# A change to a kernel

A Trainium2 kernel in Tile for eight cores. Each change is traced through the code before it is run; then its result is given, and at the end why.

## The inputs

From the reference program:

~~~python
kernel_name = 'mk_xattn_seq_d1_seqx_r2_4a6faf'
~~~

The reference program's inputs, by name, type and shape, before any split over the cores:

~~~text
x: bfloat16 [2, 2048, 512]
ctx_1024: bfloat16 [2, 77, 512]
L0_xattn_enc_in_w: bfloat16 [1536, 512]
L0_xattn_enc_in_b: bfloat16 [1536]
L0_xattn_enc_out_w: bfloat16 [512, 512]
L0_xattn_enc_out_b: bfloat16 [512]
L0_xattn_enc_ff1_w: bfloat16 [2048, 512]
L0_xattn_enc_ff1_b: bfloat16 [2048]
L0_xattn_enc_ff2_w: bfloat16 [512, 2048]
L0_xattn_enc_ff2_b: bfloat16 [512]
L0_xattn_enc_n1_s: bfloat16 [512]
L0_xattn_enc_n1_b: bfloat16 [512]
L0_xattn_enc_n2_s: bfloat16 [512]
L0_xattn_enc_n2_b: bfloat16 [512]
L0_xattn_enc_rel: bfloat16 [256, 16]
L0_xattn_dec_sa_in_w: bfloat16 [1536, 512]
L0_xattn_dec_sa_in_b: bfloat16 [1536]
L0_xattn_dec_sa_out_w: bfloat16 [512, 512]
L0_xattn_dec_sa_out_b: bfloat16 [512]
L0_xattn_dec_ca_in_w: bfloat16 [1536, 512]
L0_xattn_dec_ca_in_b: bfloat16 [1536]
L0_xattn_dec_ca_out_w: bfloat16 [512, 512]
L0_xattn_dec_ca_out_b: bfloat16 [512]
L0_xattn_dec_ff1_w: bfloat16 [2048, 512]
L0_xattn_dec_ff1_b: bfloat16 [2048]
L0_xattn_dec_ff2_w: bfloat16 [512, 2048]
L0_xattn_dec_ff2_b: bfloat16 [512]
L0_xattn_dec_n1_s: bfloat16 [512]
L0_xattn_dec_n1_b: bfloat16 [512]
L0_xattn_dec_n2_s: bfloat16 [512]
L0_xattn_dec_n2_b: bfloat16 [512]
L0_xattn_dec_n3_s: bfloat16 [512]
L0_xattn_dec_n3_b: bfloat16 [512]
L0_xattn_dec_rel_self: bfloat16 [256, 16]
L0_xattn_dec_rel_cross: bfloat16 [256, 16]
~~~

## The kernel

This version passes the check below. Parts that the changes do not touch are left out, as marked.

~~~python
import concourse.bass as bass
import concourse.tile as tile
from concourse import mybir
from concourse.masks import make_identity
BF = mybir.dt.bfloat16
F32 = mybir.dt.float32
AF = mybir.ActivationFunctionType
ALU = mybir.AluOpType
GROUPS = [list(range(8))]
D, H, T, NCTX = 512, 16, 2048, 77
EPS = 1e-6
SCALE = 32.0 ** -0.5
PRE = "L0_xattn_"
# ... lines 14 to 22 left out
def kernel(tc, ins, outs):
    with (
# ... lines 25 to 27 left out
        tc.tile_pool(name="dram", bufs=1, space=bass.MemoryType.DRAM) as dp,
# ... lines 29 to 31 left out
def _emit(tc, ins, outs, cp, wp, pp, dp):
    nc = tc.nc
    W = {k[len(PRE):]: v for k, v in ins.items() if k.startswith(PRE)}
    x, ctx, out = ins["x"], ins["ctx_1024"], outs[0]
    mm, act, dve, pool = nc.tensor.matmul, nc.scalar, nc.vector, nc.gpsimd
    psp = nc.sync.partition_id()
    pga = nc.gpsimd.partition_id()
    def ct(name, shape, dt=BF):
        return cp.tile(shape, dt, name=name)
    def wt(name, shape, dt=BF, bufs=None):
        return wp.tile(shape, dt, name=name, tag=name, bufs=bufs)
    epg = tc.sbuf_pool(name="enc", bufs=1)
    ep = epg.__enter__()
    late = {}
    def et(name, shape, dt=BF, bufs=None, tag=None):
        return ep.tile(shape, dt, name=name, tag=tag or name, bufs=bufs)
    def qt(name, shape, dt=BF, bufs=2):
        return late["p"].tile(shape, dt, name=name, tag=name, bufs=bufs)
    def pm(name="m"):
        return pp.tile([128, 512], F32, name=name, tag="m", bufs=2)
    def pmb(name="mb"):
        return pp.tile([128, 1024], BF, name=name, tag="m", bufs=2)
    ident = ct("ident", [128, 128])
    make_identity(nc, ident[:])
    anti = ct("anti", [128, 128])
    pool.memset(anti[:], 0.0)
    pool.affine_select(
        out=anti[:], in_=anti[:], compare_op=ALU.not_equal, fill=1.0, base=-127, pattern=[[1, 128]], channel_multiplier=1
    )
    ones = ct("ones", [128, 32])
    dve.memset(ones[:], 1.0)
    mhalf = ct("mhalf", [128, 8], F32)
    dve.memset(mhalf[:], -0.5)
    smr = ct("smr", [128, 9], F32)
    sml = ct("sml", [128, 16], F32)
    dve.memset(smr[:], 0.0)
    dve.memset(sml[:], 0.0)
    xs = []
    xflat = x[:, :, :].rearrange("b t d -> (b t) d")
    vraw = [ct(f"vraw{k}", [128, 128]) for k in range(2)]
    vTf = [ct(f"vTf{k}", [128, 128], F32) for k in range(2)]
    vTb = [ct(f"vTb{k}", [128, 128]) for k in range(2)]
    for k in range(2):
        dve.memset(vraw[k][:], 0.0)
    ncol = [0, 0]
    col = {}
    def vec(eng, name, src, n, k=1):
        c0 = ncol[k]
        ncol[k] += n
        col[name] = (k, c0)
        eng.dma_start(out=vraw[k][c0:c0 + n, 0:src.shape[-1]], in_=src)
    def rows(ap):
        return ap.rearrange("(c p) -> c p", p=128)
    def load_x(j):
        t = et("xs", [128, 4, D], BF, 3)
        xs.append(t)
        src = xflat[bass.ds((psp % 2) * T + 512 * j, 512), :].rearrange("(t p) d -> p t d", p=128)
        if j == 0:
            for t0 in range(0, 4, 2):
                nc.sync.dma_start(out=t[:, t0:t0 + 2, :], in_=src[:, t0:t0 + 2, :])
        else:
            nc.sync.dma_start(out=t[:], in_=src)
    relr = et("relr", [128, 2, 96])
    dve.memset(relr[:], 0.0)
    nc.scalar.dma_start(out=relr[:, :, 0:2], in_=W["enc_rel"][:, :].rearrange("(u p) h -> p u h", p=128))
    nc.scalar.dma_start(out=relr[:, :, 64:80], in_=W["dec_rel_cross"][:, :].rearrange("(u p) h -> p u h", p=128))
    nc.sync.dma_start(
        out=relr[:, :, 32:36],
        in_=W["dec_rel_self"][:, :].rearrange("(u p) h -> p u h", p=128)[:, :, bass.ds((psp // 2) * 4, 4)],
    )
    load_x(0)
    vec(nc.scalar, "n1s", rows(W["dec_n1_s"][:]), 4, 0)
    vec(nc.scalar, "n1b", rows(W["dec_n1_b"][:]), 4, 0)
    act.preload_act_table_set("natural_log_exp_and_others")
    vec(nc.sync, "sab", W["dec_sa_in_b"][:].rearrange("(t r) -> t r", t=3)[:, bass.ds((psp // 2) * 128, 128)], 3, 0)
    wsn = et("wsn", [128, 3, D])
    nc.sync.dma_start(
        out=wsn[:],
        in_=W["dec_sa_in_w"][:, :].rearrange("(t r) d -> r t d", t=3)[bass.ds((psp // 2) * 128, 128)],
    )
    bvb = ct("bvb", [128, 128])
    nc.sync.dma_start(
        out=bvb[:], in_=W["dec_sa_in_b"][bass.ds((psp // 2) * 128 + 1024, 128)].partition_broadcast(128)
    )
# ... lines 116 to 128 stand in the diff
            ("en1s", "enc_n1_s"), ("en1b", "enc_n1_b"), ("en2s", "enc_n2_s"), ("en2b", "enc_n2_b"),
            ("n2s", "dec_n2_s"), ("n2b", "dec_n2_b"), ("n3s", "dec_n3_s"), ("n3b", "dec_n3_b"),
        ):
            vec(nc.gpsimd, nm, rows(W[src][:]), 4)
        vec(nc.gpsimd, "ef1b", rows(W["enc_ff1_b"][:]), 2)
# ... lines 134 to 139 stand in the diff
        return t
    def tr_load(name, src, mk=ct):
        r, c = src.shape
        t = mk(name, [128, c // 128, r])
        nc.sync.dma_start_transpose(out=t[:], in_=src)
        return t
    def vec_transpose(k):
        ps = pmb()
        nc.tensor.transpose(ps[:, 0:128], vraw[k][:], ident[:])
        dve.tensor_copy(vTf[k][:], ps[:, 0:128])
        dve.tensor_copy(vTb[k][:], ps[:, 0:128])
    def V(name, c=0, n=1):
        k, c0 = col[name]
        return vTf[k][:, c0 + c:c0 + c + n]
    def Vb(name, c=0, n=1):
        k, c0 = col[name]
        return vTb[k][:, c0 + c:c0 + c + n]
    def ln_stats(srcs, name, bufs=None, fast=False):
        n = len(srcs)
        p = srcs[0].shape[0]
        mv = wt(name + "mv", [128, n, 2], F32, bufs)
        for i, s in enumerate(srcs):
            st = wt(name + "st", [128, 6], F32, bufs)
            dve.bn_stats(out=st[0:p, :], in_=s)
            dve.bn_aggr(out=mv[0:p, i, :], in_=st[0:p, :])
        rs = wt(name + "rs", [128, n], F32, bufs)
        ve = wt(name + "ve", [128, n], F32, bufs)
        dve.tensor_scalar(ve[0:p, :], mv[0:p, :, 1], EPS, None, ALU.add)
        if fast:
            act.activation(ve[0:p, :], ve[0:p, :], AF.Ln)
            act.activation(rs[0:p, :], ve[0:p, :], AF.Exp, scale=-0.5)
        else:
            pool.tensor_tensor(rs[0:p, :], ve[0:p, :], mhalf[0:p, 0:n], ALU.pow)
        return mv, rs
    def ln_apply(dst, src, mv, rs, i):
        p = src.shape[0]
        dve.tensor_scalar(dst, src, mv[0:p, i, 0:1], rs[0:p, i:i + 1], ALU.subtract, ALU.mult)
    wsr = et("wsr", [128, 4, 384])
    wsf = ct("wsf", [128, 4, 384])
# ... lines 179 to 198 stand in the diff
        dve.tensor_tensor(svb[:], ps[:, 0:128], bvb[:], ALU.add)
    qT = ct("qT", [128, T])
    kT = ct("kT", [128, T])
# ... lines 202 to 216 stand in the diff
            for c2 in range(2):
                c = 2 * cc + c2
                for t in range(4):
# ... lines 220 to 239 stand in the diff
                mm(
                    ps[:, t * 128:(t + 1) * 128], lhsT=xT[:, c, t * 128:(t + 1) * 128], rhs=wsf[:, c, 256:384],
                    start=c == 0, stop=c == 3,
                )
        dve.tensor_tensor(
            vS[:, 4 * j:4 * j + 4, :], ps[:].rearrange("p (a b) -> p a b", a=4),
            svb[:].unsqueeze(1).to_broadcast([128, 4, 128]), ALU.add,
        )
        yield
    LU, LS = 608, 384
    uD = dp.tile([96, LU], BF, name="uD")
    sD = dp.tile([32, LS], BF, name="sD")
    Tself = ct("Tself", [128, 4, 256])
    Tenc = ct("Tenc", [NCTX, 2, NCTX])
    Tcr = ct("Tcr", [NCTX, H, 64])
    def flip(dst, src):
        p, n = src.shape
        ps = pm()
        mm(ps[0:p, 0:n], lhsT=anti[0:p, 128 - p:128], rhs=src, start=True, stop=True)
        dve.tensor_copy(dst, ps[0:p, 0:n])
    U = et("U", [96, LU])
    ssb = et("ssb", [32, LS])
    dve.memset(ssb[:, 0:127], 0.0)
    dve.memset(ssb[:, 255:LS], 1.0)
    dve.memset(U[:], 1.0)
    fs = et("fs", [128, 4, 256], BF)
    fe = et("fe", [NCTX, 2, NCTX], BF)
    fc = et("fc", [NCTX, H, 64], BF)
    emb = et("emb", [96, 256], F32)
    nf = ct("nf", [96, 1], F32)
    def rel_tables():
        ps = pmb()
        for u in range(2):
            nc.tensor.transpose(ps[0:96, u * 128:(u + 1) * 128], relr[:, u, :], ident[:])
        dve.tensor_copy(emb[:], ps[0:96, 0:256])
        dve.tensor_scalar(nf[:], emb[:, 127:128], -1.0, None, ALU.mult)
        ex = et("ex", [96, 256], BF)
# ... lines 277 to 285 stand in the diff
        dve.tensor_copy(U[64:96, 77:204], ex[64:96, 1:128])
        e = emb[0:32, 1:77]
# ... lines 288 to 293 stand in the diff
    def other_dmas():
        nc.sync.dma_start(out=uD[:], in_=U[:])
        a = uD[:]
        nc.sync.dma_start(out=fe[:], in_=bass.AP(a.tensor, a.offset, [[1, NCTX], [LU, 2], [1, NCTX]]))
        nc.sync.dma_start(out=fc[:], in_=bass.AP(a.tensor, a.offset + 64 * LU + psp * 64, [[1, NCTX], [LU, H], [1, 64]]))
    def other_flips():
        flip(Tenc[:].rearrange("p a b -> p (a b)"), fe[:].rearrange("p a b -> p (a b)"))
        for hp in range(2):
            flip(Tcr[:, 8 * hp:8 * hp + 8, :].rearrange("p a b -> p (a b)"), fc[:, 8 * hp:8 * hp + 8, :].rearrange("p a b -> p (a b)"))
        rg = et("rg", [96, 256], F32)
        rh = et("rh", [96, 256], F32)
        dve.tensor_scalar(rg[:], emb[:], nf[:, 0:1], -35.0, ALU.add, ALU.max)
        dve.tensor_scalar(rh[:], emb[:], nf[:, 0:1], 35.0, ALU.add, ALU.min)
        dve.tensor_tensor(rg[:], rg[:], rh[:], ALU.not_equal)
        dve.tensor_reduce(smr[0:96, 8:9], rg[:], axis=mybir.AxisListType.X, op=ALU.max)
        dve.tensor_scalar(smr[0:96, 8:9], smr[0:96, 8:9], 1e30, None, ALU.mult)
# ... lines 310 to 316 stand in the diff
            for hh in range(2):
                h = 2 * pr + hh
                mm(
                    S[:, hh, qs:512], lhsT=kT[32 * h:32 * h + 32, i * 128:(i + 1) * 128],
                    rhs=qT[32 * h:32 * h + 32, 512 * j + qs:512 * (j + 1)], start=True, stop=True,
                    tile_position=(32 * h, 0),
# ... lines 323 to 336 stand in the diff
        if i == 0:
            acc["O"] = pp.tile([128, 512], F32, name="O", tag="O")
            acc["D"] = pp.tile([128, 512], F32, name="Dn", tag="Dn")
        O, Dn = acc["O"], acc["D"]
        for h in range(4):
            mm(
                O[32 * h:32 * h + 32, qs:512], lhsT=vS[:, i, 32 * h:32 * h + 32], rhs=P2[h // 2][:, h % 2, qs:512],
                start=i == 0, stop=i == last, tile_position=(0, 32 * h),
            )
        for h in range(4):
            mm(
                Dn[32 * h:32 * h + 32, qs:512], lhsT=ones[:], rhs=P2[h // 2][:, h % 2, qs:512],
# ... lines 349 to 363 stand in the diff
            inc = cc.remote_dma_broadcast_einops(dst, src, remote_sem=recv, **kw)
            cc.wait_inc(recv, inc, acquire=[dst])
    NB = 2 * NCTX
    kcT = ct("kcT", [128, 4, 2, NCTX])
    vc = ct("vc", [NCTX, 2, D])
    def affine_T(src_bf, sname, bname, dst):
        for cc in range(2):
            ps = pmb()
            for c2 in range(2):
                for b in range(2):
                    o0 = c2 * 512 + b * NCTX
                    c = 2 * cc + c2
                    tgt = ps[:, c2 * 512 + b * 78:c2 * 512 + b * 78 + NCTX]
                    nc.tensor.transpose(tgt, src_bf[:, b, c * 128:(c + 1) * 128], ident[0:NCTX, 0:NCTX])
            for c2 in range(2):
                c = 2 * cc + c2
                sv = ps[:, c2 * 512:c2 * 512 + 156].rearrange("p (b k) -> p b k", b=2)[:, :, 0:NCTX]
                dv = dst[:, c, :].rearrange("p (b k) -> p b k", b=2)
                if sname is None:
                    dve.tensor_copy(dv, sv)
                else:
# ... lines 385 to 396 stand in the diff
            for c2 in range(2):
                for t in range(3):
                    c = 2 * cc + c2
                    nc.tensor.transpose(
                        ps[:, c2 * 192 + t * 64:c2 * 192 + (t + 1) * 64], wen[:, t, c * 128:(c + 1) * 128], ident[0:64, 0:64]
# ... lines 402 to 407 stand in the diff
            for c in range(4):
                mm(ps[0:64, 0:NB], lhsT=weT[:, c, t * 64:(t + 1) * 64], rhs=cT[:, c, :], start=c == 0, stop=c == 3)
# ... lines 410 to 427 stand in the diff
            ps = pm()
            for b in range(2):
                mm(
                    ps[0:NCTX, b * NCTX:(b + 1) * NCTX], lhsT=qk[0][32 * h:32 * h + 32, b * NCTX:(b + 1) * NCTX],
                    rhs=qk[1][32 * h:32 * h + 32, b * NCTX:(b + 1) * NCTX], start=True, stop=True, tile_position=(32 * h, 0),
                )
            dve.scalar_tensor_tensor(
                out=sE[:, h, :, :], in0=ps[0:NCTX, 0:NB].rearrange("p (b k) -> p b k", b=2), scalar=SCALE,
                in1=Tenc[:, h, :].unsqueeze(1).to_broadcast([NCTX, 2, NCTX]), op0=ALU.mult, op1=ALU.add,
            )
        s4 = sE[:].rearrange("p h b k -> p (h b) k")
        mx = et("mx", [NCTX, 4], F32)
# ... lines 440 to 454 stand in the diff
                mm(
                    O[32 * h:32 * h + 32, b * NCTX:(b + 1) * NCTX], lhsT=ve[:, b, 32 * h:32 * h + 32],
                    rhs=Pe[:, 2 * h + b, :], start=True, stop=True, tile_position=(0, 32 * h),
# ... lines 458 to 466 stand in the diff
        for u in range(2):
            dve.tensor_copy(eT[64 * u:64 * u + 64, :, :], g1v[:, :, u, :])
        yield
        x1 = et("x1", [NCTX, 2, D], F32, 3, "xs")
        for b in range(2):
# ... lines 472 to 487 stand in the diff
        hT = et("ehT", [128, 2, NB], BF)
        for m in range(2):
            ps = pm()
            for c in range(4):
                mm(ps[:, 0:NB], lhsT=we1[:, c, m * 128:(m + 1) * 128], rhs=cT2[:, c, :], start=c == 0, stop=c == 3)
            dve.tensor_scalar(hT[:, m, :], ps[:, 0:NB], V("ef1b", m), 0.0, ALU.add, ALU.max)
# ... lines 494 to 510 stand in the diff
        g3v = g3[:].rearrange("p (c u) f -> p c u f", u=2)
        for u in range(2):
            dve.tensor_copy(fT[64 * u:64 * u + 64, :, :], g3v[:, :, u, :])
        dve.tensor_tensor(mT[:], fT[:], x1T[:], ALU.add)
        yield
        for oc in range(4):
            ps = pm()
            for c in range(4):
                mm(ps[:, 0:NB], lhsT=wckv[:, c, oc * 128:(oc + 1) * 128], rhs=mT[:, c, :], start=c == 0, stop=c == 3)
# ... lines 520 to 525 stand in the diff
            for c in range(4):
                mm(
# ... lines 528 to 533 stand in the diff
        ps = pm()
        for oc in range(4):
# ... lines 536 to 573 stand in the diff
            mm(ps[:], lhsT=av[:, g, :], rhs=wso[:, g, :], start=g == 0, stop=g == 3)
# ... lines 575 to 584 stand in the diff
                mm(
                    ps[:, oc * 128:(oc + 1) * 128], lhsT=wcq[:, c, oc * 128:(oc + 1) * 128], rhs=yT[:, c, :],
                    start=c == 0, stop=c == 3,
                )
        qc = qt("qc", [128, 4, 128])
        dve.tensor_tensor(
            qc[:], ps[:].rearrange("p (a b) -> p a b", a=4), qcb[:].unsqueeze(2).to_broadcast([128, 4, 128]), ALU.add
        )
        yield
        Pc = qt("Pc", [NCTX, 4, 4, 2, 64])
        for rp in range(2):
            pss = [pm(), pm()]
            for oc in range(4):
                for b in range(2):
                    o0 = oc * 128 + b * 64
                    for r2 in range(2):
                        rg = 2 * rp + r2
                        sl = slice(32 * rg, 32 * rg + 32)
                        mm(
                            pss[r2][0:NCTX, o0:o0 + 64], lhsT=kcT[sl, oc, b, :], rhs=qc[sl, oc, b * 64:(b + 1) * 64],
                            start=True, stop=True, tile_position=(32 * rg, 0),
                        )
# ... lines 607 to 618 stand in the diff
                    h = oc * 4 + rg
                    o0 = oc * 128 + b * 64
                    mm(
# ... lines 622 to 634 stand in the diff
            mm(ps[:], lhsT=oT[:, c, :], rhs=wco[:, c, :], start=c == 0, stop=c == 3)
# ... lines 636 to 645 stand in the diff
            for m1 in range(4):
                m = 4 * m4 + m1
                for c in range(4):
                    mm(
                        ps[:, m1 * 128:(m1 + 1) * 128], lhsT=w1[:, c, m * 128:(m + 1) * 128], rhs=yT[:, c, :],
                        start=c == 0, stop=c == 3,
                    )
# ... lines 653 to 659 stand in the diff
            yield
# ... lines 661 to 671 stand in the diff
            )
    def adv(g, n=1):
        for _ in range(n):
            next(g, None)
# ... lines 676 to 749 stand in the diff
~~~

## The check

Each version is built for the chip and then run in the instruction-level simulator with its race detector on. The run must end, and the outputs must be finite and agree with the reference within bounds. A version can fail by a data race, a semaphore race, a deadlock, NaN or inf, wrong values, a read of memory that it has not written, or a refusal by the build. The simulator fills memory that was never written with NaN and refuses most reads of bytes that still belong to an earlier tile. Tile gives a tile its slot at its first write; tiles of one tag take their slots in the order in which the code first writes them, while other ready work may be reordered; a deadlock over slots is found when the kernel is built.

## Change 1, to the kernel above

~~~diff
--- before.py
+++ after.py
@@ -116,13 +116,8 @@
     cx = et("cx", [NCTX, 2, D])
     wen = et("wen", [64, 3, D])
     ebv = et("ebv", [NCTX, 64])
-    def loads2():
-        load_x(1)
-        nc.sync.dma_start(out=cx[:], in_=ctx[:, :, :].rearrange("b k d -> k b d"))
-        nc.sync.dma_start(
-            out=wen[:], in_=W["enc_in_w"][:, :].rearrange("(t r) d -> r t d", t=3)[bass.ds(psp * 64, 64)]
-        )
-        load_x(2)
+    xr = [ct(f"xr{j}", [128, D]) for j in range(4)]
+    def loads_vec():
         vec(nc.gpsimd, "eb", W["enc_in_b"][:].rearrange("(t r) -> t r", t=3)[:, bass.ds(pga * 64, 64)], 3)
         nc.gpsimd.dma_start(out=ebv[:], in_=W["enc_in_b"][bass.ds(pga * 64 + 1024, 64)].partition_broadcast(NCTX))
         for nm, src in (
@@ -134,6 +129,14 @@
         vec(nc.gpsimd, "ef2b", W["enc_ff2_b"][:].unsqueeze(0), 1)
         vec(nc.gpsimd, "cab", rows(W["dec_ca_in_b"][:]), 12)
         vec(nc.gpsimd, "f1b", rows(W["dec_ff1_b"][:]), 16)
+    def load_enc():
+        nc.sync.dma_start(out=cx[:], in_=ctx[:, :, :].rearrange("b k d -> k b d"))
+        nc.sync.dma_start(
+            out=wen[:], in_=W["enc_in_w"][:, :].rearrange("(t r) d -> r t d", t=3)[bass.ds(psp * 64, 64)]
+        )
+    def load_xr(j):
+        for b in range(2):
+            nc.sync.dma_start(out=xr[j][64 * b:64 * b + 64, :], in_=x[b][bass.ds(psp * 64 + 512 * j, 64), :])
     def bcast(name, src, n=128, mk=ct):
         t = mk(name, [n, D])
         nc.gpsimd.dma_start(out=t[:], in_=src.partition_broadcast(n))
@@ -179,20 +182,21 @@
     sbias = ct("sbias", [128, 2], F32)
     svb = ct("svb", [128, 128], F32)
     def self_weights():
-        vec_transpose(0)
         for c in range(4):
             ps = pmb()
             for t in range(3):
                 nc.tensor.transpose(ps[:, t * 128:(t + 1) * 128], wsn[:, t, c * 128:(c + 1) * 128], ident[:])
             act.activation(wsr[:, c, :], ps[:, 0:384], AF.Copy)
             dve.tensor_scalar(wsf[:, c, :], wsr[:, c, :], V("n1s", c), None, ALU.mult)
+    def self_bias():
         for t in range(2):
             ps = pm()
             for c in range(4):
                 mm(ps[:, 0:1], lhsT=wsr[:, c, t * 128:(t + 1) * 128], rhs=Vb("n1b", c), start=c == 0, stop=c == 3)
             dve.tensor_scalar(sbias[:, t:t + 1], ps[:, 0:1], V("sab", t), None, ALU.add)
+    def self_vbias():
         n1bb = et("n1bb", [128, 4, 128])
-        dve.tensor_copy(n1bb[:], Vb("n1b", 0, 4).unsqueeze(2).to_broadcast([128, 4, 128]))
+        pool.tensor_copy(n1bb[:], Vb("n1b", 0, 4).unsqueeze(2).to_broadcast([128, 4, 128]))
         ps = pm()
         for c in range(4):
             mm(ps[:, 0:128], lhsT=n1bb[:, c, :], rhs=wsr[:, c, 256:384], start=c == 0, stop=c == 3)
@@ -202,15 +206,24 @@
     vS = ct("vS", [128, 16, 128])
     def qkv(j):
         first = j == 0
+        early = j <= 1
         src = [xs[j][:, t, :] for t in range(4)]
         xn = et("xn", [128, 4, D], BF, 2)
+        st = []
         for t2 in range(2):
-            mv, rs = ln_stats(src[2 * t2:2 * t2 + 2], "ln1", fast=first)
-            for t in range(2):
-                ln_apply(xn[:, 2 * t2 + t, :], src[2 * t2 + t], mv, rs, t)
-            yield
+            st.append(ln_stats(src[2 * t2:2 * t2 + 2], "ln1", fast=first))
+            if t2 == 0 and not first:
+                yield
+        if first:
+            vec_transpose(0)
+        yield
+        for t in range(4):
+            ln_apply(xn[:, t, :], src[t], *st[t // 2], t % 2)
+            if t == 1 and not first:
+                yield
         if first:
             self_weights()
+        yield
         xT = et("xT", [128, 4, 512], BF, 2)
         for cc in range(2):
             ps = pmb()
@@ -220,20 +233,24 @@
                     nc.tensor.transpose(
                         ps[:, c2 * 512 + t * 128:c2 * 512 + (t + 1) * 128], xn[:, t, c * 128:(c + 1) * 128], ident[:]
                     )
-            if first:
+            if early and cc == 0:
                 act.activation(xT[:, 2 * cc:2 * cc + 2, :], ps[:].rearrange("p (a b) -> p a b", a=2), AF.Copy)
             else:
                 dve.tensor_copy(xT[:, 2 * cc:2 * cc + 2, :], ps[:].rearrange("p (a b) -> p a b", a=2))
             yield
+        if first:
+            self_bias()
         for t, dst in ((1, kT), (0, qT)):
             ps = pm()
             for c in range(4):
                 mm(ps[:], lhsT=wsf[:, c, t * 128:(t + 1) * 128], rhs=xT[:, c, :], start=c == 0, stop=c == 3)
-            if first and t == 0:
+            if early and t == 0:
                 act.activation(dst[:, 512 * j:512 * (j + 1)], ps[:], AF.Identity, bias=sbias[:, t:t + 1])
             else:
                 dve.tensor_scalar(dst[:, 512 * j:512 * (j + 1)], ps[:], sbias[:, t:t + 1], None, ALU.add)
             yield
+        if first:
+            self_vbias()
         ps = pm()
         for t in range(4):
             for c in range(4):
@@ -277,9 +294,7 @@
         act.activation(ex[:], emb[:], AF.Exp, bias=nf[:, 0:1])
         dve.tensor_copy(ssb[:, 127:128], ex[32:64, 128:129])
         dve.tensor_copy(ssb[:, 128:255], ex[32:64, 1:128])
-        nc.scalar.dma_start(out=sD[:], in_=ssb[:])
-        a = sD[:]
-        nc.scalar.dma_start(out=fs[:], in_=bass.AP(a.tensor, a.offset, [[1, 128], [LS, 4], [1, 256]]))
+        nc.sync.dma_start(out=sD[:], in_=ssb[:])
         e = ex[64:96, 128:205]
         rev = bass.AP(e.tensor, e.offset + 76, [list(e.ap[0]), [-1, 77]])
         dve.tensor_copy(U[64:96, 0:77], rev)
@@ -288,6 +303,9 @@
         rev = bass.AP(e.tensor, e.offset + 75, [list(e.ap[0]), [-1, 76]])
         dve.tensor_copy(U[0:32, 0:76], rev)
         dve.tensor_copy(U[0:32, 76:153], emb[0:32, 128:205])
+    def load_fs():
+        a = sD[:]
+        nc.sync.dma_start(out=fs[:], in_=bass.AP(a.tensor, a.offset, [[1, 128], [LS, 4], [1, 256]]))
     def self_flip():
         for hp in range(2):
             flip(Tself[:, 2 * hp:2 * hp + 2, :].rearrange("p a b -> p (a b)"), fs[:, 2 * hp:2 * hp + 2, :].rearrange("p a b -> p (a b)"))
@@ -310,7 +328,6 @@
     a2a = [ct(f"a2a{j}", [128, 8, 64]) for j in range(4)]
     def att_scores(j, i):
         qs = 128 * max(i - 4 * j, 0)
-        r = i - 4 * j
         P2 = []
         for pr in range(2):
             S = pp.tile([128, 2, 512], F32, name="S", tag="S", bufs=2)
@@ -323,14 +340,20 @@
                 )
             P = wt("P", [128, 2, 512], BF, 6)
             act.activation(P[:, :, qs:512], S[:, :, qs:512], AF.Exp, scale=SCALE)
-            if r >= -1:
-                t0, n = (128, 128) if r < 0 else (0, min(256, 512 - qs))
-                dve.tensor_tensor(
-                    P[:, :, qs:qs + n], P[:, :, qs:qs + n], Tself[:, 2 * pr:2 * pr + 2, t0:t0 + n], ALU.mult
-                )
             P2.append(P)
         return P2
+    def att_mask(j, i, P2):
+        r = i - 4 * j
+        if r < -1:
+            return
+        qs = 128 * max(r, 0)
+        t0, n = (128, 128) if r < 0 else (0, min(256, 512 - qs))
+        for pr in range(2):
+            dve.tensor_tensor(
+                P2[pr][:, :, qs:qs + n], P2[pr][:, :, qs:qs + n], Tself[:, 2 * pr:2 * pr + 2, t0:t0 + n], ALU.mult
+            )
     acc = {}
+    pend = []
     def att_values(j, i, P2):
         qs = 128 * max(i - 4 * j, 0)
         last = 4 * j + 3
@@ -349,15 +372,18 @@
                 start=i == 0, stop=i == last, tile_position=(0, 32 * h),
             )
         if i == last:
-            on = wt("on", [128, 8, 64])
-            normalize(on[:].rearrange("p a b -> p (a b)"), O[:], Dn[:], 128, 512, j)
-            exchange(a2a[j][:], on[:], rearrange="R p S f -> S p R f")
-    def normalize(dst, o, d, p, n, c):
+            rr = recip(Dn[:], 128, 512, j)
+            def finish():
+                on = wt("on", [128, 8, 64])
+                dve.tensor_tensor(on[:].rearrange("p a b -> p (a b)"), O[:], rr[:], ALU.mult)
+                exchange(a2a[j][:], on[:], rearrange="R p S f -> S p R f")
+            pend.append(finish)
+    def recip(d, p, n, c):
         ld = wt("ld", [128, 512], F32, 1)
         act.activation(ld[0:p, 0:n], d, AF.Ln, accum_out=sml[0:p, c:c + 1])
         rr = wt("rr", [128, 512], F32)
         act.activation(rr[0:p, 0:n], ld[0:p, 0:n], AF.Exp, scale=-1.0, accum_out=smr[0:p, c:c + 1])
-        dve.tensor_tensor(dst, o, rr[0:p, 0:n], ALU.mult)
+        return rr
     def exchange(dst, src, **kw):
         with tc.collective(replica_groups=GROUPS, shared_outs=[dst], sems=1) as cc:
             (recv,) = cc.sems
@@ -385,12 +411,11 @@
                     dve.tensor_scalar(dv, sv, V(sname, c), V(bname, c), ALU.mult, ALU.add)
     def encoder():
         mv, rs = ln_stats([cx[:, b, :] for b in range(2)], "eln")
-        cn = et("cn", [NCTX, 2, D], BF, 2, "c2")
+        cbs = []
         for b in range(2):
-            ln_apply(cn[:, b, :], cx[:, b, :], mv, rs, b)
-        cT = et("cT", [128, 4, NB], BF)
-        affine_T(cn, "en1s", "en1b", cT)
-        yield
+            cb = et(f"cb{b}", [NCTX, D], F32)
+            pool.tensor_tensor(cb[:], cx[:, b, :], beo[:], ALU.add)
+            cbs.append(cb)
         weT = et("weT", [128, 4, 192])
         for cc in range(2):
             ps = pmb()
@@ -402,6 +427,13 @@
                     )
             dve.tensor_copy(weT[:, 2 * cc:2 * cc + 2, :], ps[:, 0:384].rearrange("p (a b) -> p a b", a=2))
         yield
+        cn = et("cn", [NCTX, 2, D], BF, 2, "c2")
+        for b in range(2):
+            ln_apply(cn[:, b, :], cx[:, b, :], mv, rs, b)
+        yield
+        cT = et("cT", [128, 4, NB], BF)
+        affine_T(cn, "en1s", "en1b", cT)
+        yield
         qk = []
         for t in range(2):
             ps = pm()
@@ -410,18 +442,6 @@
             dst = et(f"eqk{t}", [64, NB], BF)
             dve.tensor_scalar(dst[:], ps[0:64, 0:NB], V("eb", t)[0:64], None, ALU.add)
             qk.append(dst)
-        ve = et("evs", [NCTX, 2, 64], BF)
-        ps = pm()
-        for b in range(2):
-            for c in range(4):
-                mm(
-                    ps[0:NCTX, b * 64:(b + 1) * 64], lhsT=cT[:, c, b * NCTX:(b + 1) * NCTX], rhs=weT[:, c, 128:192],
-                    start=c == 0, stop=c == 3,
-                )
-        dve.tensor_tensor(
-            ve[:], ps[0:NCTX, 0:128].rearrange("p (b d) -> p b d", b=2),
-            ebv[:].unsqueeze(1).to_broadcast([NCTX, 2, 64]), ALU.add,
-        )
         yield
         sE = et("sE", [NCTX, 2, 2, NCTX], F32)
         for h in range(2):
@@ -440,15 +460,30 @@
         dve.tensor_reduce(mx[:], s4, axis=mybir.AxisListType.X, op=ALU.max)
         dve.tensor_tensor(s4, s4, mx[:].unsqueeze(2).to_broadcast([NCTX, 4, NCTX]), ALU.subtract)
         act.activation(s4, s4, AF.Exp)
+        ve = et("evs", [NCTX, 2, 64], BF)
+        ps = pm()
+        for b in range(2):
+            for c in range(4):
+                mm(
+                    ps[0:NCTX, b * 64:(b + 1) * 64], lhsT=cT[:, c, b * NCTX:(b + 1) * NCTX], rhs=weT[:, c, 128:192],
+                    start=c == 0, stop=c == 3,
+                )
+        dve.tensor_tensor(
+            ve[:], ps[0:NCTX, 0:128].rearrange("p (b d) -> p b d", b=2),
+            ebv[:].unsqueeze(1).to_broadcast([NCTX, 2, 64]), ALU.add,
+        )
+        yield
         dve.tensor_reduce(mx[:], s4, axis=mybir.AxisListType.X, op=ALU.add)
         dve.reciprocal(mx[:], mx[:])
         Pn = et("Pn", [NCTX, 4, NCTX])
         dve.tensor_tensor(Pn[:], s4, mx[:].unsqueeze(2).to_broadcast([NCTX, 4, NCTX]), ALU.mult)
+        yield
         ps = pmb()
         for i in range(4):
             nc.tensor.transpose(ps[0:NCTX, i * 78:i * 78 + NCTX], Pn[:, i, :], ident[0:NCTX, 0:NCTX])
         Pe = et("Pe", [NCTX, 4, NCTX], BF)
         dve.tensor_copy(Pe[:], ps[0:NCTX, 0:312].rearrange("p (i k) -> p i k", i=4)[:, :, 0:NCTX])
+        yield
         O = pm()
         for h in range(2):
             for b in range(2):
@@ -458,9 +493,9 @@
                 )
         eo = et("eo", [64, NB], BF)
         dve.tensor_copy(eo[:], O[0:64, 0:NB])
-        yield
         g1 = et("g1", [64, 8, NB], tag="g")
         exchange(g1[:], eo[:], repeat="R p f -> S p R f")
+        yield
         yield
         eT = et("eT", [128, 4, NB], BF)
         g1v = g1[:].rearrange("p (c u) f -> p c u f", u=2)
@@ -472,16 +507,16 @@
             ps = pm()
             for c in range(4):
                 mm(ps[0:NCTX, :], lhsT=eT[:, c, b * NCTX:(b + 1) * NCTX], rhs=weo[:, c, :], start=c == 0, stop=c == 3)
-            cb = et(f"cb{b}", [NCTX, D], F32, 2, "c2")
-            pool.tensor_tensor(cb[:], cx[:, b, :], beo[:], ALU.add)
-            dve.tensor_tensor(x1[:, b, :], ps[0:NCTX, :], cb[:], ALU.add)
-        yield
+            dve.tensor_tensor(x1[:, b, :], ps[0:NCTX, :], cbs[b][:], ALU.add)
         mv, rs = ln_stats([x1[:, b, :] for b in range(2)], "eln2")
-        cn2 = et("cn2", [NCTX, 2, D], BF, 2, "c2")
         x1b = et("x1b", [NCTX, 2, D], BF, 2, "c2")
         for b in range(2):
+            pool.tensor_copy(x1b[:, b, :], x1[:, b, :])
+        yield
+        cn2 = et("cn2", [NCTX, 2, D], BF, 2, "c2")
+        for b in range(2):
             ln_apply(cn2[:, b, :], x1[:, b, :], mv, rs, b)
-            pool.tensor_copy(x1b[:, b, :], x1[:, b, :])
+        yield
         cT2 = et("cT2", [128, 4, NB], BF)
         affine_T(cn2, "en2s", "en2b", cT2)
         yield
@@ -494,17 +529,19 @@
         g2 = et("g2", [128, 8, 2 * NB])
         exchange(g2[:], hT[:].rearrange("p a b -> p (a b)"), repeat="R p f -> S p R f")
         yield
-        g2v = g2[:].rearrange("p r (m f) -> p (r m) f", m=2)
         x1T = et("x1T", [128, 4, NB], BF)
         affine_T(x1b, None, None, x1T)
+        yield
+        yield
+        g2v = g2[:].rearrange("p r (m f) -> p (r m) f", m=2)
         ps = pm()
         for c in range(16):
             mm(ps[0:64, 0:NB], lhsT=we2[:, c, :], rhs=g2v[:, c, :], start=c == 0, stop=c == 15)
-        yield
         ef = et("ef", [64, NB], BF)
         dve.tensor_scalar(ef[:], ps[0:64, 0:NB], V("ef2b")[0:64], None, ALU.add)
         g3 = et("g3", [64, 8, NB], tag="g")
         exchange(g3[:], ef[:], repeat="R p f -> S p R f")
+        yield
         yield
         fT = et("fT", [128, 4, NB], BF)
         mT = et("mT", [128, 4, NB], BF)
@@ -520,6 +557,8 @@
             dve.tensor_scalar(
                 kcT[:, oc, :, :].rearrange("p b k -> p (b k)"), ps[:, 0:NB], V("cab", 4 + oc), None, ALU.add
             )
+            if oc == 1:
+                yield
         yield
         for b in range(2):
             ps = pm()
@@ -528,6 +567,7 @@
                     ps[0:NCTX, :], lhsT=mT[:, c, b * NCTX:(b + 1) * NCTX], rhs=wckv[:, c, 512:1024], start=c == 0, stop=c == 3
                 )
             dve.tensor_tensor(vc[:, b, :], ps[0:NCTX, :], bcv[:], ALU.add)
+        yield
     qcb = ct("qcb", [128, 4], F32)
     f1b = ct("f1b", [128, 16], F32)
     def fold_weights():
@@ -536,38 +576,42 @@
             for c in range(4):
                 mm(ps[:, oc:oc + 1], lhsT=wcq[:, c, oc * 128:(oc + 1) * 128], rhs=Vb("n2b", c), start=c == 0, stop=c == 3)
         dve.tensor_tensor(qcb[:], ps[:, 0:4], V("cab", 0, 4), ALU.add)
+        for c in range(4):
+            dve.tensor_scalar(wcq[:, c, :], wcq[:, c, :], V("n2s", c), None, ALU.mult)
+    def fold_ff():
         ps = pm()
         for oc in range(16):
             for c in range(4):
                 mm(ps[:, oc:oc + 1], lhsT=w1[:, c, oc * 128:(oc + 1) * 128], rhs=Vb("n3b", c), start=c == 0, stop=c == 3)
         dve.tensor_tensor(f1b[:], ps[:, 0:16], V("f1b", 0, 16), ALU.add)
         for c in range(4):
-            dve.tensor_scalar(wcq[:, c, :], wcq[:, c, :], V("n2s", c), None, ALU.mult)
-        for c in range(4):
             dve.tensor_scalar(w1[:, c, :], w1[:, c, :], V("n3s", c), None, ALU.mult)
-    def ln_T(y, name, fast, c):
-        mv, rs = ln_stats([y], name, fast=fast)
-        pool.tensor_copy(sml[:, c:c + 1], mv[:, 0, 1:2])
-        yn = wt(name + "n", [128, D])
-        ln_apply(yn[:], y, mv, rs, 0)
-        ps = pmb()
-        for c in range(4):
-            nc.tensor.transpose(ps[:, c * 128:(c + 1) * 128], yn[:, c * 128:(c + 1) * 128], ident[:])
-        yT = wt(name + "T", [128, 4, 128])
-        dve.tensor_copy(yT[:].rearrange("p a b -> p (a b)"), ps[:, 0:512])
-        return yT
     def post(j):
+        fast = j >= 2
         def pm(tag=None):
             if j < 3:
                 return pp.tile([128, 512], F32, name="m", tag="m", bufs=2)
             if tag:
                 return pp.tile([128, 512], F32, name=tag, tag=tag)
             return pp.tile([128, 2, 512], F32, name="S", tag="S", bufs=2)[:, 0, :]
-        xr = qt("xr", [128, D], BF, 2)
-        for b in range(2):
-            nc.sync.dma_start(out=xr[64 * b:64 * b + 64, :], in_=x[b][bass.ds(psp * 64 + 512 * j, 64), :])
+        def ln_T(y, name, c, mid):
+            mv, rs = ln_stats([y], name, fast=fast)
+            pool.tensor_copy(sml[:, c:c + 1], mv[:, 0, 1:2])
+            mid()
+            yield
+            yn = wt(name + "n", [128, D])
+            ln_apply(yn[:], y, mv, rs, 0)
+            yield
+            ps = pmb() if j < 3 else pm().bitcast(BF)
+            for c in range(4):
+                nc.tensor.transpose(ps[:, c * 128:(c + 1) * 128], yn[:, c * 128:(c + 1) * 128], ident[:])
+            yT = wt(name + "T", [128, 4, 128])
+            dve.tensor_copy(yT[:].rearrange("p a b -> p (a b)"), ps[:, 0:512])
+            yield
+            return yT
         xb = qt("xb", [128, D], F32)
-        pool.tensor_tensor(xb[:], xr[:], bso[:], ALU.add)
+        pool.tensor_tensor(xb[:], xr[j][:], bso[:], ALU.add)
+        yield
         ps = pm()
         av = a2a[j][:].rearrange("p (g b) q -> p g (b q)", b=2)
         for g in range(4):
@@ -575,10 +619,7 @@
         y1 = qt("y1", [128, D], F32)
         dve.tensor_tensor(y1[:], ps[:], xb[:], ALU.add)
         y1b = qt("y1b", [128, D], F32)
-        pool.tensor_tensor(y1b[:], y1[:], bco[:], ALU.add)
-        yield
-        yT = ln_T(y1[:], "ln2", j >= 2, 8 + j)
-        yield
+        yT = yield from ln_T(y1[:], "ln2", 8 + j, lambda: pool.tensor_tensor(y1b[:], y1[:], bco[:], ALU.add))
         ps = pm()
         for oc in range(4):
             for c in range(4):
@@ -607,12 +648,20 @@
             for r2 in range(2):
                 rg = 2 * rp + r2
                 act.activation(Pc[:, rg].rearrange("p a b c -> p (a b c)"), pss[r2][0:NCTX, :], AF.Exp, scale=SCALE)
-                if j == 0:
-                    tv = Tcr[:].rearrange("p (o r) q -> p o r q", r=4)[:, :, rg, :]
-                    for b in range(2):
-                        dve.tensor_tensor(Pc[:, rg, :, b, :], Pc[:, rg, :, b, :], tv, ALU.mult)
+            yield
+        if j == 0:
+            for rg in range(4):
+                tv = Tcr[:].rearrange("p (o r) q -> p o r q", r=4)[:, :, rg, :]
+                for b in range(2):
+                    dve.tensor_tensor(Pc[:, rg, :, b, :], Pc[:, rg, :, b, :], tv, ALU.mult)
             yield
         O, Dn = pm("O"), pm("Dn")
+        for rg in range(4):
+            mm(
+                Dn[32 * rg:32 * rg + 32, :], lhsT=ones[0:NCTX, :], rhs=Pc[:, rg].rearrange("p a b c -> p (a b c)"),
+                start=True, stop=True, tile_position=(0, 32 * rg),
+            )
+        rr = recip(Dn[:], 128, 512, 4 + j)
         for oc in range(4):
             for b in range(2):
                 for rg in range(4):
@@ -622,13 +671,9 @@
                         O[32 * rg:32 * rg + 32, o0:o0 + 64], lhsT=vc[:, b, 32 * h:32 * h + 32], rhs=Pc[:, rg, oc, b, :],
                         start=True, stop=True, tile_position=(0, 32 * rg),
                     )
-        for rg in range(4):
-            mm(
-                Dn[32 * rg:32 * rg + 32, :], lhsT=ones[0:NCTX, :], rhs=Pc[:, rg].rearrange("p a b c -> p (a b c)"),
-                start=True, stop=True, tile_position=(0, 32 * rg),
-            )
+        yield
         oT = qt("oT", [128, 4, 128])
-        normalize(oT[:].rearrange("p a b -> p (a b)"), O[:], Dn[:], 128, 512, 4 + j)
+        dve.tensor_tensor(oT[:].rearrange("p a b -> p (a b)"), O[:], rr[:], ALU.mult)
         yield
         ps = pm()
         for c in range(4):
@@ -636,10 +681,7 @@
         y2 = qt("y2", [128, D], F32)
         dve.tensor_tensor(y2[:], ps[:], y1b[:], ALU.add)
         y2b = qt("y2b", [128, D], F32)
-        pool.tensor_tensor(y2b[:], y2[:], bf2[:], ALU.add)
-        yield
-        yT = ln_T(y2[:], "ln3", j >= 2, 12 + j)
-        yield
+        yT = yield from ln_T(y2[:], "ln3", 12 + j, lambda: pool.tensor_tensor(y2b[:], y2[:], bf2[:], ALU.add))
         hT = qt("hT", [128, 16, 128])
         for m4 in range(4):
             ps = pm()
@@ -653,7 +695,7 @@
             for m1 in range(4):
                 m = 4 * m4 + m1
                 pv = ps[:, m1 * 128:(m1 + 1) * 128]
-                if j == 3 and m4 % 2 == 0:
+                if fast and m4 % 2 == 0:
                     act.activation(hT[:, m, :], pv, AF.Relu, bias=f1b[:, m:m + 1])
                 else:
                     dve.tensor_scalar(hT[:, m, :], pv, f1b[:, m:m + 1], 0.0, ALU.add, ALU.max)
@@ -661,11 +703,13 @@
         ps = pm()
         for m in range(16):
             mm(ps[:], lhsT=hT[:, m, :], rhs=w2[:, m, :], start=m == 0, stop=m == 15)
-        yield
-        yo = qt("yo", [128, D], BF, 2)
+            if m % 4 == 3 and m < 15 and not fast:
+                yield
+        yo = qt("yo", [128, D], BF)
         dve.tensor_tensor(yo[:], ps[:], y2b[:], ALU.add)
-        og = qt("og", [128, 8, D], BF, 2)
+        og = qt("og", [128, 8, D], BF)
         exchange(og[:], yo[:], repeat="R p f -> S p R f")
+        yield
         for b in range(2):
             nc.sync.dma_start(
                 out=out[b][512 * j:512 * (j + 1), :].rearrange("(r i) d -> i r d", i=64), in_=og[64 * b:64 * b + 64, :, :]
@@ -676,74 +720,91 @@
     def rest(g):
         for _ in g:
             pass
+    def both(*gs):
+        gs = list(gs)
+        done = object()
+        while gs:
+            gs = [g for g in gs if next(g, done) is not done]
+            yield
     blocks = [(j, i) for j in range(4) for i in range(4 * j + 4)]
     state = {}
     def att_step(n, fill):
         j, i = blocks[n]
-        P2 = state.pop(n) if n in state else att_scores(j, i)
-        if n + 1 < len(blocks) and (blocks[n + 1][0] == j or n + 1 in (12, 24)):
+        if n not in state:
+            state[n] = att_scores(j, i)
+            att_mask(j, i, state[n])
+        P2 = state.pop(n)
+        nxt = n + 1 < len(blocks) and n + 1 != 4
+        if nxt:
             state[n + 1] = att_scores(*blocks[n + 1])
+        for f in pend[:]:
+            f()
+            pend.remove(f)
         fill()
+        if nxt:
+            att_mask(*blocks[n + 1], state[n + 1])
         att_values(j, i, P2)
-    q1, q2, q3, en = qkv(1), qkv(2), qkv(3), encoder()
-    loads2()
+    q0 = qkv(0)
+    load_x(1)
+    q1 = qkv(1)
+    loads_vec()
     rel_tables()
-    q0 = qkv(0)
-    adv(q0, 2)
-    rest(q0)
-    self_flip()
+    load_enc()
+    load_fs()
+    load_x(2)
+    q2 = qkv(2)
     weo = tr_load("weo", W["enc_out_w"][:, :], et)
     we1 = tr_load("we1", W["enc_ff1_w"][:, :], et)
     we2 = tr_load("we2", W["enc_ff2_w"][:, :], et)
+    wckv = tr_load("wckv", W["dec_ca_in_w"][512:1536, :])
+    beo = bcast("beo", W["enc_out_b"][:], NCTX, et)
+    bso = bcast("bso", W["dec_sa_out_b"][:])
+    bcv = bcast("bcv", W["dec_ca_in_b"][1024:1536], NCTX)
+    bco = bcast("bco", W["dec_ca_out_b"][:])
+    bf2 = bcast("bf2", W["dec_ff2_b"][:])
     other_dmas()
+    adv(q0, 2)
     load_x(3)
-    wckv = tr_load("wckv", W["dec_ca_in_w"][512:1536, :])
+    q3 = qkv(3)
+    for j in range(4):
+        load_xr(j)
+    adv(q1, 2)
+    adv(q0, 1)
+    adv(q1, 1)
+    rest(q0)
+    self_flip()
+    vec_transpose(1)
+    en = encoder()
+    fill = both(q1, en)
+    for n in range(0, 4):
+        att_step(n, lambda: adv(fill, 1))
+        if n == 1:
+            other_flips()
+    rest(q1)
+    fill = both(q2, en)
+    for n in range(4, 12):
+        att_step(n, lambda: adv(fill, 1))
+    rest(q2)
+    fill = both(q3, en)
     wso = tr_load("wso", W["dec_sa_out_w"][:, :])
     wcq = tr_load("wcq", W["dec_ca_in_w"][0:512, :])
     wco = tr_load("wco", W["dec_ca_out_w"][:, :])
     w1 = tr_load("w1", W["dec_ff1_w"][:, :])
     w2 = tr_load("w2", W["dec_ff2_w"][:, :])
-    adv(q1, 3)
-    for n in range(0, 4):
-        att_step(n, lambda: adv(q1, 1))
-    rest(q1)
-    beo = bcast("beo", W["enc_out_b"][:], NCTX, et)
-    bso = bcast("bso", W["dec_sa_out_b"][:])
-    bcv = bcast("bcv", W["dec_ca_in_b"][1024:1536], NCTX)
-    bco = bcast("bco", W["dec_ca_out_b"][:])
-    bf2 = bcast("bf2", W["dec_ff2_b"][:])
-    vec_transpose(1)
-    other_flips()
-    def f1():
-        adv(q2)
-        adv(en)
-    for n in range(4, 12):
-        att_step(n, f1)
-    rest(q2)
-    def f2():
-        adv(q3)
-        adv(en)
-    for n in range(12, 20):
-        att_step(n, f2)
+    for n in range(12, 21):
+        att_step(n, lambda: adv(fill, 1))
     rest(q3)
     rest(en)
     fold_weights()
     epg.__exit__(None, None, None)
     with tc.sbuf_pool(name="late", bufs=1) as late["p"]:
         p0, p1, p2, p3 = post(0), post(1), post(2), post(3)
-        def f3():
-            adv(p0, 2)
-        def f4():
-            adv(p1, 1)
-        for n in range(20, 28):
-            att_step(n, f3)
-        rest(p0)
-        for n in range(28, 40):
-            att_step(n, f4)
-        rest(p1)
-        done = object()
-        while True:
-            a = next(p2, done)
-            b = next(p3, done)
-            if a is done and b is done:
-                break
+        for n in range(21, 26):
+            att_step(n, lambda: adv(p0, 2))
+        fold_ff()
+        fill = both(p0, p1)
+        for n in range(26, 40):
+            att_step(n, lambda: adv(fill, 1))
+        for f in pend:
+            f()
+        rest(both(p0, p1, p2, p3))
~~~

### Trace

1. Hunks in order.
 - Loads: `loads2` is split into `loads_vec`, `load_enc` and `load_xr`; new `xr0..3` [128,512] BF.
 - Self weights: split into `self_weights`, `self_bias`, `self_vbias`; `n1bb` copy moves to GpSimd.
 - `qkv`: yields change; some PSUM copies move to ScalarE.
 - Relative tables: `sD`/`fs` DMAs go to the sync queue, with `load_fs` separate.
 - Attention: mask moves to `att_mask`; `normalize` becomes `recip` plus a deferred `finish` in `pend`.
 - Encoder: reordered; own `cb0`, `cb1` buffers; more yields.
 - Folding: `fold_ff` split off.
 - `post`: local `ln_T`, Dn before O, PSUM tiles held across yields, ScalarE Relu for j=2.
 - Driver: `both`, new `att_step`, new call order and trip counts.

2. Loads. Does each vector reach `vraw` before its transpose? n1s, n1b and sab use k=0 and are loaded before any generator runs; `vec_transpose(0)` runs in q0's first segment. All k=1 vectors come from `loads_vec()`, ahead of `vec_transpose(1)`. `xs` has three slots: `load_x(3)` reuses xs0's, whose last reads, q0's `ln_apply` lines, are traced by `adv(q0, 2)` just before. Closed there.

3. Self weights. `n1bb` reads `vTb` and writes SBUF on GpSimd, with no PSUM operand, so it is legal there. `self_bias` runs before the first k projection, which reads `sbias`; `self_vbias` runs before q0's value add, which reads `svb`. Each has its writer.

4. `sD`, `fs`. `ssb` is filled and sent to `sD` in `rel_tables()`; `load_fs()` follows in the trace, and `self_flip()` comes later. Two DMAs on one queue do not order a read after a write; the dependency through the DRAM tile supplies the wait, as the semaphores are generated from tile accesses. Closed by `sD` being a pool tile.

5. `qkv` segments for j ≥ 1, one `next` each:
 - 1: stats for t2=0, then `if t2 == 0 and not first: yield`.
 - 2: stats for t2=1, plain `yield`.
 - 3: applies t=0,1, yield at `t == 1`.
 - 4: applies t=2,3, then the added `yield`.
 - 5, 6: xT for cc=0,1.
 - 7: kT columns of j.
 - 8: qT columns of j.
 - 9: vS.
 Before the change the list was 1, 2 stats and applies; 3, 4 xT; 5 kT; 6 qT; 7 vS. So the qT write moves from the sixth `next` to the eighth. Does every reader of qT still come later? Step 6 tests it.

6. Driver trips. Blocks: j=0 is n 0..3, j=1 is 4..11, j=2 is 12..23, j=3 is 24..39.
 - q1: three `next` calls, four from n=0..3, then `rest(q1)`. Block 4 is not prefetched because of `n + 1 != 4`, so `att_scores(1, 0)` is traced after `rest(q1)`. Closed.
 - q2: no advance before `fill = both(q2, en)`. Each `att_step` for n=4..11 gives it one `next`. In `att_step(11)`, `nxt` is true because 12 is neither 4 nor past 40, so `state[n + 1] = att_scores(*blocks[n + 1])` runs before `fill()`. Calls made by then: n=4,5,6,7,8,9,10, seven in all. The seventh is the kT segment.
 - `att_scores(2, 0)` has qs=0 and reads `rhs=qT[32 * h:32 * h + 32, 1024:1536]`. The only writer of those columns is `dst[:, 512 * j:512 * (j + 1)]` with j=2 and t=0, which is traced in the eighth `next`, inside `fill()` of the same step.
 Could the scheduler place the write first? Dependencies follow traced accesses: the matmul is traced as a read with no prior writer of those bytes, and the later write becomes a write after read, which must wait for it. `qT` is a `ct` tile, with its slot since q0's write of columns 0..511, and nothing fills the rest. The read therefore sees never-written bytes. In the old code seven calls covered the sixth segment, so it was safe.

7. Is block 24 hit likewise? q3 gets nine calls at n=12..20 and then `rest(q3)`, while block 24 is prefetched at n=23. Closed there.

8. Deferred `finish`. O for j=0 is produced at n=3; `finish` runs in `att_step(4)` before `att_values(1, 0)` first writes a new O. `O`, `rr` and `j` are call locals. The last one runs in `for f in pend`, ahead of `post(3)`, which uses tag O. Order holds.

9. Encoder. `beo` is broadcast before `encoder()` first runs. Tag c2 with two slots takes cn, x1b, cn2; cn is dead after `affine_T(cn...)`. `other_flips()` at n=1 precedes the scores segment, the fifth `next` at n=4. No fault.

10. `post`. p0 takes ten segments over n=21..25, then `fold_ff()` precedes its `w1` reads. During the held w2 sum of p0, p1 asks for Dn and O of tag m; Dn is written first and its last read, the Ln in `recip`, comes before O's first write, so the one slot of tag m beside the held tile serves both in turn. When p2 needs two m tiles in the sixth final round, p1 has just finished its w2 sum in that round. No cycle is visible.

11. Space. xr adds 4096 bytes and cb0/cb1 4096 more per partition. The `wp` pool's default `bufs` is among the left-out lines, so the total cannot be formed; the sum of visible tiles is close to the limit if that default is 2, and this stays a risk only.

12. Weighing. The read of `qT[:, 1024:1536]` before its write is fixed by the trace order and occurs on every schedule and every core. The space total is only possible. The forecast is a failure by the prefetch of block 12, reading never-written memory, which the simulator holds as NaN.

Verdict before the run: it reads memory that it has not written, or goes out of bounds (chance of passing: 4 in 100).

### Result

The version read memory that it had not written, or went out of bounds.

~~~text
concourse.bass_interp.WorkerFailure: Worker process crashed during simulation: 1 (exit code 1), 2 (exit code 1), 3 (exit code 1), 4 (exit code 1), 5 (exit code 1), 6 (exit code 1), 7 (exit code 1), 8 (exit code 1)
Worker 1 raised RuntimeError: Attempt to read data for sbuf tensor qT_167 (id: 33) accessed memory that's uninitialized
(The other workers' errors are in this exception's `raised`, and on stderr.)
~~~

## Trying a fix

Step 6 found it: `qT_167` in the message is `qT`, and the unwritten bytes are columns 1024 to 1535, read by `att_scores(2, 0)` in `att_step(11)` after only seven `next` calls on `q2`; the write is in the eighth. One more advance of `q2` before the loop keeps the prefetch.

~~~diff
--- before.py
+++ after.py
@@ -782,4 +782,5 @@
             other_flips()
     rest(q1)
+    adv(q2, 1)
     fill = both(q2, en)
     for n in range(4, 12):
~~~

With one call ahead of the loop, the fill of step 10 is the eighth call on `q2` and writes the qT columns, so the prefetch in step 11 finds a writer. The moved segment is only the statistics of `xs[2]`, which `load_x(2)` has loaded; no tile is added and the order within each tag stays. Block 24 is already covered. The remaining risk is a second fault in the deferred exchanges or in `post`, hidden by the crash. Chance of passing: 85 in 100.

The patched version passed the check.

The run confirms the cause and cures the fault in the simulator; the patched version was not run on a chip. It keeps the prefetch of block 12 and gives up no part of the change. Two claims in the forecast are false: "The moved segment is only the statistics" (all later q2 segments move one step earlier too) and "the order within each tag stays" (tag `m` interleaves q2 and `en` anew). Excluding `n + 1 == 12` in `nxt` as well would also mend it by the code, without that prefetch; this was not run.

## Why change 1 failed

The deciding rule is in the code's trace order: a tile dependency can make a read wait only for a write traced earlier. Before change 1 this prefetch was protected by the count alone: the segment with the qT write came early enough for the calls made before block 12 was prefetched. The added yields used up that margin, with no guard in `nxt` for this block.

A chip would be harmed too: by the code, the scores would use whatever bytes lay in those columns (not run).

The trace in hindsight. Step 6 decided it, resting on the segment list of step 5; both counts hold. One clause in step 6 is false: "nothing fills the rest" of qT. q1 writes columns 512..1023, and only the later ranges are unwritten then.

Step 1 has a small slip as well: `load_xr` does not come from `loads2` but takes over the `xr` loads that `post` made; the forecast does not rest on it.

Step 11's "close to the limit" is a guess over left-out pool defaults; the patched version leaves every tile's size and buffer count unchanged and passes, so that doubt is settled. The same pass settles the slot question of step 10 and the `finish` order of step 8 for the simulator. Step 7's nine calls for q3 before block 24 hold.

To carry over. When yields are added to a generator that is advanced a fixed number of times, recount which segment holds each write and compare it with the calls made before the first read of it in trace order, including a read in a prefetch placed ahead of that step's own advance.
